# A change to a kernel

A Trainium2 kernel in Tile for eight cores. Each change is traced through the code before it is run; then its result is given, and at the end why.

## The inputs

From the reference program:

~~~python
kernel_name = 'mk_prb_d1_jaxref_r8_33caee'
~~~

The reference program's inputs, by name, type and shape, before any split over the cores:

~~~text
L0_attn_x: bfloat16 [1, 2048, 128]
L0_attn_Wq: bfloat16 [128, 128]
L0_attn_bq: bfloat16 [128]
L0_attn_Wk: bfloat16 [128, 128]
L0_attn_bk: bfloat16 [128]
L0_attn_Wv: bfloat16 [128, 128]
L0_attn_bv: bfloat16 [128]
L0_attn_Wo: bfloat16 [128, 128]
L0_attn_bo: bfloat16 [128]
L0_attn_U: bfloat16 [8, 8]
L0_attn_V: bfloat16 [8, 8]
L0_ffn_Wqkv: bfloat16 [6, 128, 3072]
L0_ffn_q_scale: bfloat16 [6, 64]
L0_ffn_k_scale: bfloat16 [6, 64]
L0_ffn_Wo: bfloat16 [6, 1024, 128]
L0_ffn_ln_g: bfloat16 [6, 128]
L0_ffn_ln_b: bfloat16 [6, 128]
L0_ffn_W1: bfloat16 [6, 128, 682]
L0_ffn_b1: bfloat16 [6, 682]
L0_ffn_W2: bfloat16 [6, 341, 128]
L0_ffn_b2: bfloat16 [6, 128]
~~~

## The kernel

This version passes the check below.

~~~python
import numpy as np
import ml_dtypes
from concourse import mybir
import concourse.bass as bass
F32 = mybir.dt.float32
BF = mybir.dt.bfloat16
I32 = mybir.dt.int32
AF = mybir.ActivationFunctionType
ALU = mybir.AluOpType
AX = mybir.AxisListType
PSUM = bass.MemoryType.PSUM
GRP = [list(range(8))]
NEG = -1.0e30
NL = 6
ORDER0 = ("bbbbvsvbsh" "aabbaabbahhvbbvaabbvhvaah"
          "BsaaBBsBBvsBaasBvsABsBpsAAsAAsAMAMAMA")
ORDER = ("bMbMbMbMvvbh" "aabbaabbEahEhvEbbvaaEbbEvhMMEaaMvh"
         "BEaaBBMEBBvEMBaaMBvMABEBpMXAAMMXAXAMXAMXMXAXAXA")
FORDER = "fffEEEEfff"
_SH = ("core_a", "core_b", "hbm")
def input_shard_spec():
    return {
        "L0_attn_Wq": (_SH, None),
        "L0_attn_bq": (_SH,),
        "L0_attn_Wk": (_SH, None),
        "L0_attn_bk": (_SH,),
        "L0_attn_Wv": (_SH, None),
    }
class _Pack:
    def __init__(self):
        self.n = 0
        self.parts = []
        self.loc = {}
    def add(self, name, arr):
        arr = np.asarray(arr, np.float32)
        full = np.zeros((128, arr.shape[1]), np.float32)
        full[: arr.shape[0]] = arr
        self.loc[name] = (self.n, arr.shape[1])
        self.parts.append(full)
        self.n += arr.shape[1]
    def array(self):
        return np.concatenate(self.parts, 1)
def _consts():
    b = _Pack()
    p = np.arange(128)
    b.add("ident", np.eye(128))
    q = p % 32
    kk = np.arange(64)
    ok = (kk[None] >= q[:, None]) & (kk[None] <= q[:, None] + 32)
    b.add("maskS", np.where(ok, 0.0, NEG))
    b.add("cmat", np.eye(128) - 1.0 / 128)
    b.add("ones", np.ones((128, 2)) / 128.0)
    b.add("bones", np.stack([p < 64, p >= 64], 1))
    R = np.zeros((8, 128))
    R[p % 8, p] = 1
    b.add("R", R)
    b.add("bmask", (p[:, None] // 8) == (np.arange(128)[None] // 8))
    bm2 = np.zeros((16, 4, 3, 8))
    for g in range(4):
        if g % 2 == 0:
            bm2[g * 4:g * 4 + 8, g] = 1
    b.add("bm2", bm2.reshape(16, -1))
    f = _Pack()
    half = np.arange(0, 64, 2.0)
    inv = 1.0 / 10000.0 ** (half / 64)
    base = (half + 25.6) / 89.6
    base = np.concatenate([base, base])
    inv = np.concatenate([inv, inv])
    sgn = np.where(np.arange(64) < 32, -1.0, 1.0)
    tb = np.zeros((128, 3, 4, 64))
    for t in range(3):
        pos = (p + 128 * t) if t < 2 else (p % 32 - 32)
        ang = pos[:, None] * inv[None]
        sc = base[None] ** (pos[:, None] / 16.0)
        tb[:, t, 0] = np.cos(ang) * sc * 8.0
        tb[:, t, 1] = np.cos(ang) / sc
        tb[:, t, 2] = sgn * np.sin(ang) * sc * 8.0
        tb[:, t, 3] = sgn * np.sin(ang) / sc
    f.add("tb", tb.reshape(128, -1))
    r = p % 32
    nm = np.zeros((128, 4))
    nm[:, 0] = np.where((r >= 17) & (r < 25), -1.0, 0.0)
    nm[:, 1] = np.where((r >= 9) & (r < 17), -1.0, 0.0)
    nm[:, 2] = (r == 0)
    f.add("nm", nm)
    cores = []
    for c in range(8):
        k = _Pack()
        okc = ok.copy()
        if c == 0:
            okc[:32, :32] = False
        k.add("maskS0", np.where(okc, 0.0, NEG))
        sx = np.zeros((128, 8, 128))
        if c > 0:
            sx[:, c - 1] = np.eye(128)
        k.add("selx", sx.reshape(128, -1))
        k.add("flag", np.full((128, 2), float(c > 0)))
        cores.append(k.array())
    return b, f, k.loc, np.stack(cores)
def kernel(tc, ins, outs):
    nc = tc.nc
    V, S, G, T = nc.vector, nc.scalar, nc.gpsimd, nc.tensor
    x = ins["L0_attn_x"][0]
    out = outs[0][0]
    bp, fp, kloc, karr = _consts()
    bt = nc.inline_tensor(bp.array().astype(ml_dtypes.bfloat16), name="cst_b")
    ft = nc.inline_tensor(fp.array().astype(np.float32), name="cst_f")
    idt = nc.inline_tensor(np.eye(128).astype(np.float32), name="cst_i")
    kt = nc.inline_tensor(karr.astype(ml_dtypes.bfloat16), name="cst_k")
    pid = nc.partition_id()
    prv = (pid + 7) % 8
    from contextlib import ExitStack
    with ExitStack() as es:
        es.enter_context(tc.manual_schedule(engines={mybir.EngineType.PE}))
        cp = es.enter_context(tc.tile_pool(name="cst", bufs=1))
        wp = es.enter_context(tc.tile_pool(name="wts", bufs=1))
        sp = es.enter_context(tc.tile_pool(name="work", bufs=2))
        sp1 = es.enter_context(tc.tile_pool(name="work1", bufs=1))
        ap_ = es.enter_context(tc.tile_pool(name="awork", bufs=2))
        pb = es.enter_context(tc.tile_pool(name="psb", bufs=4, space=PSUM))
        pa = es.enter_context(tc.tile_pool(name="psa", bufs=1, space=PSUM))
        def bank(nm):
            return pb.tile([128, 512], F32, name=nm, tag="b")
        def bankb(nm):
            return pb.tile([128, 1024], BF, name=nm, tag="b")
        cb = cp.tile([128, bp.n], BF, name="cb")
        cf = cp.tile([128, fp.n], F32, name="cf")
        ck = cp.tile([128, karr.shape[2]], BF, name="ck")
        xo = cp.tile([128, 2, 128], BF, name="xo")
        xh = cp.tile([64, 128], BF, name="xh")
        xo2 = cp.tile([128, 2, 128], BF, name="xo2")
        idf = cp.tile([128, 128], F32, name="idf")
        nc.sync.dma_start(out=xo[:], in_=x[bass.ds(pid * 256, 256), :].rearrange("(t p) c -> p t c", p=128))
        nc.sync.dma_start(out=xh[:], in_=x[bass.ds(prv * 256 + 192, 64), :])
        nc.scalar.dma_start(out=idf[:], in_=idt[:, :])
        nc.scalar.dma_start(out=cb[:], in_=bt[:, :])
        def C(n, rows=128):
            o, w = bp.loc[n]
            return cb[0:rows, o:o + w]
        def CF(n, rows=128):
            o, w = fp.loc[n]
            return cf[0:rows, o:o + w]
        def CK(n):
            o, w = kloc[n]
            return ck[:, o:o + w]
        ident, identf = C("ident"), idf[:]
        Wqkv = [wp.tile([128, 3072], BF, name=f"wqkv{l}", tag="wqkv", bufs=2) for l in range(NL)]
        Wo = [wp.tile([128, 8, 128], BF, name=f"wo{l}") for l in range(NL)]
        W1 = [wp.tile([128, 682], BF, name=f"w1{l}") for l in range(NL)]
        W2 = [wp.tile([128, 3, 128], BF, name=f"w2{l}") for l in range(NL)]
        cols = wp.tile([128, 12, NL], BF, name="cols")
        sct = wp.tile([128, NL, 2, 64], BF, name="sct")
        ZQ = [wp.tile([128, 2, 512], BF, name=f"ZQ{g}") for g in range(4)]
        zv = wp.tile([128, 16, 2, 128], BF, name="zv")
        G.memset(cols[:], 0.0)
        G.memset(zv[:], 0.0)
        G.memset(zv[:, :, 0, 8:9], 1.0)
        G.memset(zv[:, :, 1, 40:41], 1.0)
        for g in range(4):
            G.memset(ZQ[g][0:64, 1, :], 0.0)
            G.memset(ZQ[g][64:128, 0, :], 0.0)
        SZ = [128, 128, 85]
        def load_w(l):
            if l == 0:
                for c in (0, 1, 2):
                    nc.sync.dma_start(out=Wqkv[l][:, c * 1024:c * 1024 + 1024], in_=ins["L0_ffn_Wqkv"][l, :, c * 1024:c * 1024 + 1024])
            else:
                nc.sync.dma_start(out=Wqkv[l][:], in_=ins["L0_ffn_Wqkv"][l])
        def load_r(l):
            nc.sync.dma_start(out=Wo[l][:], in_=ins["L0_ffn_Wo"][l].rearrange("(c p) o -> p c o", p=128))
            nc.sync.dma_start(out=W1[l][:], in_=ins["L0_ffn_W1"][l])
            nc.sync.dma_start(out=W2[l][:, 0:2, :], in_=ins["L0_ffn_W2"][l, 0:256, :].rearrange("(c p) o -> p c o", p=128))
            nc.sync.dma_start(out=W2[l][0:85, 2, :], in_=ins["L0_ffn_W2"][l, 256:341, :])
        def load_small():
            for j, n in ((0, "q"), (1, "k")):
                src = ins[f"L0_ffn_{n}_scale"][:, :].unsqueeze(0)
                nc.sync.dma_start(out=sct[:, :, j, :], in_=src.to_broadcast([128, NL, 64]))
        def load_cols():
            for i in range(2):
                for c in range(3):
                    o = 341 * i + 128 * c
                    nc.sync.dma_start(out=cols[0:SZ[c], 3 * i + c, :], in_=ins["L0_ffn_b1"][:, o:o + SZ[c]].rearrange("l p -> p l"))
            for i, n in enumerate(("ln_g", "ln_b", "b2")):
                nc.sync.dma_start(out=cols[:, 6 + i, :], in_=ins["L0_ffn_" + n].rearrange("l p -> p l"))
        wq = wp.tile([16, 3, 128], BF, name="wq")
        bqk = wp.tile([16, 2], BF, name="bqk")
        uv = wp.tile([8, 2, 8], BF, name="uv")
        wof = wp.tile([128, 128], BF, name="wof")
        bcol = wp.tile([128, 2], BF, name="bcol")
        def load_a():
            for i, n in enumerate(("Wq", "Wk", "Wv")):
                nc.scalar.dma_start(out=wq[:, i, :], in_=ins["L0_attn_" + n][:, :])
            nc.scalar.dma_start(out=bqk[:, 0:1], in_=ins["L0_attn_bq"][:].unsqueeze(1))
            nc.scalar.dma_start(out=bqk[:, 1:2], in_=ins["L0_attn_bk"][:].unsqueeze(1))
            nc.scalar.dma_start(out=uv[:, 0, :], in_=ins["L0_attn_U"][:, :])
            nc.scalar.dma_start(out=uv[:, 1, :], in_=ins["L0_attn_V"][:, :])
        def load_a2():
            nc.sync.dma_start(out=wof[:], in_=ins["L0_attn_Wo"][:, :])
            nc.sync.dma_start(out=bcol[:, 0:1], in_=ins["L0_attn_bv"][:].unsqueeze(1))
            nc.sync.dma_start(out=bcol[:, 1:2], in_=ins["L0_attn_bo"][:].unsqueeze(1))
        load_w(0)
        nc.sync.dma_start(out=cf[:], in_=ft[:, :])
        nc.sync.dma_start(out=ck[:], in_=kt[bass.ds(pid, 1)].rearrange("o p f -> (o p) f"))
        load_small()
        load_a()
        load_r(0)
        load_w(1)
        load_cols()
        load_a2()
        for l in range(1, NL):
            load_r(l)
        for l in range(2, NL):
            load_w(l)
        nc.sync.dma_start(out=xo2[:], in_=x[bass.ds(pid * 256, 256), :].rearrange("(p t) c -> p t c", t=2))
        def rsqrt(dst, s, np_, n, nm, tg="", E=None):
            E = E or V
            y = sp.tile([128, n], F32, name=f"rsy{nm}", tag=f"rsy{n}{tg}")
            t = sp.tile([128, n], F32, name=f"rst{nm}", tag=f"rst{n}{tg}")
            E.tensor_scalar(y[0:np_].bitcast(I32), s.bitcast(I32), -0.5, float(0x5F3759DF), op0=ALU.mult, op1=ALU.add)
            if E is G:
                for i in range(2):
                    G.tensor_tensor(t[0:np_], y[0:np_], y[0:np_], op=ALU.mult)
                    G.tensor_tensor(t[0:np_], t[0:np_], s, op=ALU.mult)
                    G.tensor_scalar(t[0:np_], t[0:np_], -0.5, 1.5, op0=ALU.mult, op1=ALU.add)
                    G.tensor_tensor(dst if i == 1 else y[0:np_], t[0:np_], y[0:np_], op=ALU.mult)
                return
            for i in range(2):
                E.scalar_tensor_tensor(t[0:np_], y[0:np_], -0.5, y[0:np_], op0=ALU.mult, op1=ALU.mult)
                E.tensor_tensor(t[0:np_], t[0:np_], s, op=ALU.mult)
                E.scalar_tensor_tensor(dst if i == 1 else y[0:np_], t[0:np_], 1.5, y[0:np_], op0=ALU.add, op1=ALU.mult)
        def ln_tok(src, np_, n, dst, nm):
            mv = sp.tile([128, n, 2], F32, name=f"mv{nm}", tag=f"mv{nm}")
            st = sp.tile([128, n, 6], F32, name=f"st{nm}", tag=f"st{nm}")
            for i in range(n):
                V.bn_stats(st[0:np_, i, :], src[0:np_, i, :])
                V.bn_aggr(mv[0:np_, i, :], st[0:np_, i, :])
            ve = sp.tile([128, n], F32, name=f"ve{nm}", tag=f"ve{nm}")
            rs = sp.tile([128, n], F32, name=f"rr{nm}", tag=f"rr{nm}")
            V.tensor_scalar(ve[0:np_], mv[0:np_, :, 1], 1e-5, None, op0=ALU.add)
            rsqrt(rs[0:np_], ve[0:np_], np_, n, nm, nm, V)
            for i in range(n):
                V.tensor_scalar(dst[0:np_, i, :], src[0:np_, i, :], mv[0:np_, i, 0:1], rs[0:np_, i:i + 1], op0=ALU.subtract, op1=ALU.mult)
        wmt = cp.tile([128, 512], BF, name="wmt")
        V.memset(wmt[:], 1.0)
        def warm(n, after=None):
            with ExitStack() as ws:
                ws.enter_context(tc.high_priority(-3000))
                wb = pa.tile([128, 512], F32, name="wb", tag="ax", bufs=3)
                for _ in range(n):
                    T.matmul(wb[:], wmt[:, 0:128], wmt[:], start=True, stop=True)
        warm(14)
        xno = cp.tile([128, 2, 128], F32, name="xno")
        ln_tok(xo, 128, 2, xno, "o")
        xhv = xh[:].unsqueeze(1)
        xnh = cp.tile([64, 1, 128], F32, name="xnh")
        ln_tok(xhv, 64, 1, xnh, "h")
        xT = sp.tile([128, 256], F32, name="xT0", tag="xT")
        p0 = bank("p0")
        for t in range(2):
            T.transpose(p0[:, t * 128:t * 128 + 128], xno[:, t, :], identf)
        warm(6, T.transpose(p0[:, 256:320], xnh[:, 0, :], idf[0:64, 0:64]).ins)
        V.tensor_copy(xT[:], p0[:, 0:256])
        flag = cp.tile([128, 1], F32, name="flagf")
        V.tensor_copy(flag[:], CK("flag")[:, 0:1])
        hx0 = sp.tile([128, 34], F32, name="hx0")
        V.tensor_scalar(hx0[:, 0:33], p0[:, 256 + 31:256 + 64], flag[:], None, op0=ALU.mult)
        xg = wp.tile([128, 8, 512], BF, name="xg")
        xs_ = cp.tile([128, 512], BF, name="xhl")
        V.tensor_copy(xs_[:, 0:256], p0[:, 0:256])
        V.tensor_tensor(xs_[:, 256:512], p0[:, 0:256], xs_[:, 0:256], op=ALU.subtract)
        with tc.collective(replica_groups=GRP, shared_outs=[xg[:]], sems=1) as cc:
            (recv,) = cc.sems
            cc.remote_dma_broadcast_einops(xg[:], xs_[:], remote_sem=recv, repeat="R p f -> S p R f")
            cc.wait_inc(recv, 16, acquire=[xg[:]])
        colf = cp.tile([128, 12, NL], F32, name="colf")
        b1f = cp.tile([128, 6, NL], F32, name="b1f")
        tabs = []
        for l in range(NL):
            tb = wp.tile([128, 3, 4, 64], BF, name=f"tb{l}")
            E = V if l == 0 else G
            tbc = CF("tb").rearrange("p (t j c) -> p t j c", t=3, j=4)
            E.tensor_tensor(tb[:, :, 0:2, :], tbc[:, :, 0:2, :], sct[:, l].unsqueeze(1).to_broadcast([128, 3, 2, 64]), op=ALU.mult)
            for i in range(2):
                E.tensor_tensor(tb[:, :, 2:4, 32 * i:32 * i + 32], tbc[:, :, 2:4, 32 * i:32 * i + 32],
                                sct[:, l, :, 32 - 32 * i:64 - 32 * i].unsqueeze(1).to_broadcast([128, 3, 2, 32]), op=ALU.mult)
            tabs.append(tb)
        def prep_b1():
            V.tensor_copy(colf[:], cols[:])
            V.tensor_copy(b1f[:], colf[:, 0:6, :])
            b1p = bank("b1p")
            for l in range(NL):
                for i in range(6):
                    off = 341 * (i // 3) + 128 * (i % 3)
                    n = SZ[i % 3]
                    T.matmul(b1p[0:n, l * 6 + i:l * 6 + i + 1], W1[l][:, off:off + n], cols[:, 7, l:l + 1], start=True, stop=True)
            for i in range(6):
                n = SZ[i % 3]
                pv_ = b1p[0:n, 0:36].rearrange("p (l i) -> p l i", l=NL)[:, :, i]
                V.tensor_tensor(b1f[0:n, i, :], pv_, colf[0:n, i, :], op=ALU.add)
        def exchange(mine, n, nm):
            return exchange_b(exchange_a(mine, n, nm), n, nm)
        def exchange_a(mine, n, nm):
            ev = sp.tile([128, 8, n], BF, name=f"ev{nm}", tag=f"ev{n}")
            with tc.collective(replica_groups=GRP, shared_outs=[ev[:]], sems=1) as cc:
                (recv,) = cc.sems
                cc.remote_dma_broadcast_einops(ev[:], mine[:], remote_sem=recv, repeat="R p f -> S p R f")
                cc.wait_inc(recv, 16, acquire=[ev[:]])
            return ev
        def exchange_b(ev, n, nm):
            hx = bank(f"hx{nm}")
            sx = CK("selx").rearrange("p (r c) -> p r c", r=8)
            for r in range(8):
                gate[nm[0]] = T.matmul(hx[:, 0:n], sx[:, r, :], ev[:, r, :], start=(r == 0), stop=(r == 7)).ins
            return hx
        def abank(nm):
            return pa.tile([128, 512], F32, name=nm, tag="ax", bufs=3)
        def amax(nm):
            return pa.tile([128, 512], F32, name=nm, tag="ax", bufs=3)
        wu = sp1.tile([128, 128], BF, name="wu")
        bvf = sp1.tile([128, 2], F32, name="bvf")
        YN = wp.tile([128, 16, 16], BF, name="YN")
        ZK = wp.tile([128, 2048], BF, name="ZK")
        BU = sp1.tile([128, 16, 8], BF, name="BU")
        BV = sp1.tile([128, 16, 8], BF, name="BV")
        def a_setup():
            pr = abank("prep")
            T.matmul(pr[:, 0:16], C("R", 8), uv[:].rearrange("p a b -> p (a b)"), start=True, stop=True)
            rep = sp1.tile([128, 2, 8], BF, name="rep")
            V.tensor_copy(rep[:], pr[:, 0:16].rearrange("p (a b) -> p a b", a=2))
            bm = C("bmask").rearrange("p (h r) -> p h r", h=16)
            V.tensor_tensor(BU[:], bm, rep[:, 0, :].unsqueeze(1).to_broadcast([128, 16, 8]), op=ALU.mult)
            V.tensor_tensor(BV[:], bm, rep[:, 1, :].unsqueeze(1).to_broadcast([128, 16, 8]), op=ALU.mult)
            BV2 = sp1.tile([16, 4, 32], BF, name="BV2")
            V.memset(BV2[:], 0.0)
            V.tensor_tensor(BV2[:, :, 1:25].rearrange("p g (i r) -> p g i r", i=3),
                            C("bm2", 16).rearrange("p (g i r) -> p g i r", g=4, i=3),
                            rep[0:16, 1, :].unsqueeze(1).unsqueeze(1).to_broadcast([16, 4, 3, 8]), op=ALU.mult)
            BV2f = BV2[:].rearrange("p g r -> p (g r)")
            yield
            pr2 = abank("prep2")
            T.matmul(pr2[:, 0:128], wq[:, 0, :], BV2f, start=True, stop=True)
            T.matmul(pr2[:, 128:256], wq[:, 1, :], BV2f, start=True, stop=True)
            T.matmul(pr2[:, 256:272], wq[:, 2, :], BV[0:16, 0:2, :].rearrange("p h r -> p (h r)"), start=True, stop=True)
            T.matmul(pr2[:, 280:281], BV2f, bqk[:, 0:1], start=True, stop=True)
            T.matmul(pr2[:, 281:282], BV2f, bqk[:, 1:2], start=True, stop=True)
            wz = sp1.tile([128, 2, 272], BF, name="wz")
            V.tensor_copy(wz[:, 0, :], pr2[:, 0:272])
            V.tensor_tensor(wz[:, 1, :], pr2[:, 0:272], wz[:, 0, :], op=ALU.subtract)
            zb = sp1.tile([128, 2], F32, name="zb")
            sq8 = float(1.0 / np.sqrt(np.float32(8.0)))
            V.tensor_scalar(zb[:, 0:1], pr2[:, 280:281], sq8, None, op0=ALU.mult)
            V.tensor_tensor(zb[:, 1:2], pr2[:, 281:282], CF("nm")[:, 2:3], op=ALU.add)
            yield
            for g in range(4):
                gs = slice(g * 512, g * 512 + 512)
                xhi_g = xg[:, 2 * g:2 * g + 2, 0:256]
                xlo_g = xg[:, 2 * g:2 * g + 2, 256:512]
                for qk in range(2):
                    pz = abank("pz")[:]
                    wsl = slice(qk * 128, qk * 128 + 128)
                    T.matmul(pz, wz[:, 0, wsl], xhi_g, start=True, stop=False)
                    T.matmul(pz, wz[:, 1, wsl], xhi_g, start=False, stop=False)
                    T.matmul(pz, wz[:, 0, wsl], xlo_g, start=False, stop=True)
                    zf = ap_.tile([128, 512], F32, name=f"zf{qk}{g}", tag="zf", bufs=1)
                    S.activation(zf[:], pz, AF.Identity, bias=zb[:, qk:qk + 1], scale=(sq8 if qk == 0 else 1.0))
                    zh = ap_.tile([128, 512], BF, name=f"zh{qk}{g}", tag="zh", bufs=1)
                    S.activation(zh[:], pz, AF.Identity, bias=zb[:, qk:qk + 1], scale=(sq8 if qk == 0 else 1.0))
                    if qk == 0:
                        for h in range(2):
                            r = slice(64 * h, 64 * h + 64)
                            V.scalar_tensor_tensor(ZQ[g][r, h, :], zh[r, :], CF("nm")[r, qk:qk + 1], zf[r, :], op0=ALU.mult, op1=ALU.add)
                    else:
                        V.scalar_tensor_tensor(ZK[:, gs], zh[:], CF("nm")[:, qk:qk + 1], zf[:], op0=ALU.mult, op1=ALU.add)
                yield
            pvz = abank("pvz")
            for t in range(16):
                T.matmul(pvz[:, t * 16:t * 16 + 16], xg[:, t // 2, (t % 2) * 128:(t % 2) * 128 + 128], wz[:, 0, 256:272], start=True, stop=True)
            for h in range(2):
                V.tensor_copy(zv[:, :, h, 32 * h:32 * h + 8], pvz[:, 0:256].rearrange("p (t h r) -> p t h r", t=16, h=2)[:, :, h])
            yield
        def a_oproj():
            pw1 = abank("pw1")
            pwt = pw1[:].bitcast(BF)
            T.transpose(pwt[:, 0:128], wof[:], ident)
            woT = sp1.tile([128, 128], BF, name="woT")
            V.tensor_copy(woT[:], pwt[:, 0:128])
            yield
            pw2 = abank("pw2")
            T.matmul(pw2[:, 0:128], BU[:].rearrange("p h r -> p (h r)"), woT[:], start=True, stop=True)
            T.matmul(pw2[:, 128:129], BV[:].rearrange("p h r -> p (h r)"), bcol[:, 0:1], start=True, stop=True)
            T.matmul(pw2[:, 129:130], ident, bcol[:, 1:2], start=True, stop=True)
            V.tensor_copy(wu[:], pw2[:, 0:128])
            V.tensor_copy(bvf[:, 0:1], pw2[:, 128:129])
            V.tensor_copy(bvf[:, 1:2], pw2[:, 129:130])
            yield
        nmbs = {}
        enext = [0]
        tail = [False]
        def a_pass1(qc):
            mp = ap_.tile([128, 2, 4, 4], F32, name=f"mp{qc}", tag="mp")
            for qt in range(4):
                for kc in range(4):
                    if tail[0]:
                        ps2 = [amax("ps0"), amax("ps1")]
                        for h in range(2):
                            r = slice(64 * h, 64 * h + 64)
                            T.matmul(ps2[h][:], ZQ[qc][r, h, qt * 128:qt * 128 + 128], ZK[r, kc * 512:kc * 512 + 512], start=True, stop=True)
                        for h in range(2):
                            V.tensor_reduce(mp[:, h, qt, kc:kc + 1], ps2[h][:], axis=AX.X, op=ALU.max)
                        yield
                        continue
                    for h in range(2):
                        ps = amax("ps")
                        T.matmul(ps[:], ZQ[qc][:, h, qt * 128:qt * 128 + 128], ZK[:, kc * 512:kc * 512 + 512], start=True, stop=True)
                        V.tensor_reduce(mp[:, h, qt, kc:kc + 1], ps[:], axis=AX.X, op=ALU.max)
                        yield
            nm_ = ap_.tile([128, 2, 4], F32, name=f"nm{qc}", tag="nm")
            V.tensor_reduce(nm_[:], mp[:], axis=AX.X, op=ALU.max, negate=True)
            nmb = ap_.tile([128, 8], BF, name=f"nmb{qc}", tag="nmb")
            V.tensor_copy(nmb[:], nm_[:].rearrange("p h q -> p (h q)"))
            nmbs[qc] = nmb
        def a_pass2(qc):
            nmb = nmbs[qc]
            pm = abank("pm")
            for h in range(2):
                for qt in range(4):
                    T.matmul(pm[64 * h:64 * h + 1, qt * 128:qt * 128 + 128], nmb[:, h * 4 + qt:h * 4 + qt + 1], ident, start=True, stop=True)
            for h in range(2):
                S.copy(ZQ[qc][64 * h:64 * h + 1, h, :], pm[64 * h:64 * h + 1, :])
            yield
            yield
            pv_ = pa.tile([128, 512], F32, name="pv", tag="av", bufs=1)
            prev = []
            def flush():
                kc, h, PA = prev.pop(0)
                T.matmul(pv_[:], zv[:, kc, h, :], PA[:], start=(kc == 0 and h == 0), stop=(kc == 15 and h == 1), skip_group_check=True)
            for kc in range(16):
                if tail[0]:
                    pes = [bank("pe0"), bank("pe1")]
                    PAs = [ap_.tile([128, 512], BF, name=f"PA{qc}{kc}{h}", tag="PA", bufs=6) for h in range(2)]
                    for h in range(2):
                        r = slice(64 * h, 64 * h + 64)
                        T.matmul(pes[h][:], ZK[r, kc * 128:kc * 128 + 128], ZQ[qc][r, h, :], start=True, stop=True)
                    for h in range(2):
                        S.activation(PAs[h][:], pes[h][:], AF.Exp)
                    while len(prev) > 2:
                        flush()
                    for h in range(2):
                        prev.append((kc, h, PAs[h]))
                    yield
                    continue
                for h in range(2):
                    if len(prev) == 3:
                        flush()
                    pe = abank("pe")
                    T.matmul(pe[:], ZK[:, kc * 128:kc * 128 + 128], ZQ[qc][:, h, :], start=True, stop=True)
                    PA = ap_.tile([128, 512], BF, name=f"PA{qc}{kc}{h}", tag="PA", bufs=6)
                    S.activation(PA[:], pe[:], AF.Exp)
                    prev.append((kc, h, PA))
                    yield
            while len(prev) > 1:
                flush()
            yield
            flush()
            ys = ap_.tile([64, 512], F32, name=f"ys{qc}", tag="ys")
            S.copy(ys[:], pv_[0:64, :])
            enext[0] = qc + 1
            yield
            pyt = abank("pyt")
            for qt in range(4):
                T.transpose(pyt[:, qt * 64:qt * 64 + 64], ys[:, qt * 128:qt * 128 + 128], idf[0:64, 0:64])
            pv4 = pyt[:, 0:256].rearrange("p (q h r) -> p q h r", q=4, h=2)
            rdy = ap_.tile([128, 4, 2], F32, name=f"rdy{qc}", tag="rdy")
            V.reciprocal(rdy[:], pv4[:, :, :, 8])
            V.tensor_tensor(YN[:, qc * 4:qc * 4 + 4, :].rearrange("p q (h r) -> p q h r", h=2), pv4[:, :, :, 0:8],
                            rdy[:].unsqueeze(3).to_broadcast([128, 4, 2, 8]), op=ALU.mult)
        done = {"s": 0, "M": 0}
        def s_all():
            yield from a_setup()
            done["s"] = 1
        def m_all():
            for qc in range(4):
                yield from a_pass1(qc)
                done["M"] = qc + 1
        def e_all():
            for qc in range(4):
                while done["M"] <= qc:
                    next(gens["M"], None)
                yield from a_pass2(qc)
        gens = {"s": s_all(), "M": m_all(), "E": e_all()}
        epos = [0]
        seg = []
        def pull(kd):
            if not done["s"]:
                kd = "s"
            elif kd == "s":
                kd = "M"
            elif kd in "EX" and done["M"] <= enext[0]:
                if kd == "E":
                    return
                kd = "M"
            if kd in "EX":
                kd = "E"
                epos[0] += 1
            next(gens[kd], None)
        gate = {}
        for l in range(NL):
            if l > 0:
                pay = sp.tile([128, 34], BF, name=f"pay{l}", tag="pay")
                V.tensor_copy(pay[:], xT[:, 222:256])
                eva = exchange_a(pay, 34, f"a{l}")
            xs = sp.tile([128, 288], BF, name=f"xs{l}", tag="xs")
            V.tensor_copy(xs[0:64, 160:288], xT[0:64, 128:256])
            S.copy(xs[64:128, 160:288], xT[64:128, 127:255])
            V.tensor_copy(xs[0:64, 32:160], xT[0:64, 0:128])
            S.copy(xs[64:128, 33:160], xT[64:128, 0:127])
            W = Wqkv[l]
            kT = sp.tile([128, 8, 288], BF, name=f"kT{l}", tag="kT", bufs=1)
            qT = sp.tile([128, 8, 256], BF, name=f"qT{l}", tag="qT", bufs=1)
            xn2 = sp.tile([128, 256], F32, name=f"x2{l}", tag="xT")
            VW = [sp.tile([128, 4, 512], BF, name=f"vw{l}{t}", tag=f"vw{t}") for t in range(2)]
            tb = tabs[l]
            Wv = W[:, 2048:3072].rearrange("p (i e f) -> p i e f", i=4, e=2)
            def vwin(t, w):
                pvw = bank("pvw")
                for par in range(2):
                    T.matmul(pvw[64 * par:64 * par + 64, :], xs[:, t * 128 + 32 * w:t * 128 + 32 * w + 64], Wv[:, :, par, :], start=True, stop=True)
                S.copy(VW[t][:, w, :], pvw[:])
            def vals():
                for t, w in ((1, 3), (1, 2), (1, 1), (1, 0), (0, 3), (0, 2), (0, 1), (0, 0)):
                    vwin(t, w)
                    yield
            def halo():
                if l == 0:
                    hx = hx0
                else:
                    hx = exchange_b(eva, 34, f"a{l}")[:, 1:34]
                S.copy(xs[0:64, 0:32], hx[0:64, 1:33])
                S.copy(xs[64:128, 0:33], hx[64:128, 0:33])
                yield
                ph = bank("ph")
                for c in range(8):
                    T.matmul(ph[:, c * 32:c * 32 + 32], W[:, 1024 + c * 128:1024 + c * 128 + 128], xs[:, 0:32], start=True, stop=True)
                sqh = sp.tile([128, 8, 32], BF, name=f"sqh{l}", tag="sqh")
                S.activation(sqh[:], ph[:, 0:256].rearrange("p (c k) -> p c k", c=8), AF.Square)
                yield
                ssh = bank("ssh")
                for c in range(8):
                    g, j = c // 2, c % 2
                    T.matmul(ssh[32 * g:32 * g + 32, 2 * j:2 * j + 2], sqh[:, c, :], C("bones"), start=True, stop=True)
                kvh = bank("kvh")
                for g in range(4):
                    T.matmul(kvh[32 * g:32 * g + 32, 0:256], xs[:, 0:32], W[:, 1024 + g * 256:1024 + g * 256 + 256], start=True, stop=True)
                ssv = sp.tile([128, 4], F32, name=f"ssv{l}", tag="ssv4")
                V.tensor_scalar(ssv[:], ssh[:, 0:4], 1e-24, None, op0=ALU.max)
                rsh = sp.tile([128, 4], F32, name=f"rsh{l}", tag="rsh")
                rsqrt(rsh[:], ssv[:], 128, 4, f"h{l}", E=G)
                khn = sp.tile([128, 4, 64], BF, name=f"khn{l}", tag="khn")
                V.tensor_tensor(khn[:], kvh[:, 0:256].rearrange("p (h c) -> p h c", h=4), rsh[:].unsqueeze(2).to_broadcast([128, 4, 64]), op=ALU.mult)
                yield
                khc = sp.tile([128, 4, 64], BF, name=f"khc{l}", tag="khc")
                khs = sp.tile([128, 4, 64], BF, name=f"khs{l}", tag="khs")
                G.tensor_tensor(khc[:], khn[:], tb[:, 2, 1, :].unsqueeze(1).to_broadcast([128, 4, 64]), op=ALU.mult)
                for i in range(2):
                    G.tensor_tensor(khs[:, :, 32 * i:32 * i + 32], khn[:, :, 32 - 32 * i:64 - 32 * i],
                                    tb[:, 2, 3, 32 * i:32 * i + 32].unsqueeze(1).to_broadcast([128, 4, 32]), op=ALU.mult)
                yield
                kth = bank("kth")
                for j in range(2):
                    T.matmul(kth[:, j * 128:j * 128 + 128], khc[:, 2 * j:2 * j + 2, :], ident, start=True, stop=False)
                    T.matmul(kth[:, j * 128:j * 128 + 128], khs[:, 2 * j:2 * j + 2, :], ident, start=False, stop=True)
                S.copy(kT[:, :, 0:32].rearrange("p (g j) k -> p j g k", j=2), kth[:, 0:256].rearrange("p (j g k) -> p j g k", j=2, g=4))
            def qk(t):
                xt = xs[:, 32 + t * 128:160 + t * 128]
                sq = sp.tile([128, 16, 128], BF, name=f"sq{l}{t}", tag="sq")
                for b4 in range(4):
                    pr = bank("pr")
                    for i in range(4):
                        c = b4 * 4 + i
                        gate["pr"] = T.matmul(pr[:, i * 128:i * 128 + 128], W[:, c * 128:c * 128 + 128], xt, start=True, stop=True).ins
                    S.activation(sq[:, b4 * 4:b4 * 4 + 4, :], pr[:].rearrange("p (c k) -> p c k", c=4), AF.Square)
                    yield
                ss = bank("ss")
                for c in range(16):
                    gate["ss"] = T.matmul(ss[:, 2 * c:2 * c + 2], sq[:, c, :], C("bones"), start=True, stop=True).ins
                ssv = sp.tile([128, 32], F32, name=f"sv{l}{t}", tag="ssv32")
                V.tensor_scalar(ssv[:], ss[:, 0:32], 1e-24, None, op0=ALU.max)
                rs = sp.tile([128, 32], F32, name=f"rs{l}{t}", tag="rs32")
                rsqrt(rs[:], ssv[:], 128, 32, f"{l}{t}")
                yield
                qn = sp.tile([128, 32, 64], BF, name=f"qn{l}{t}", tag="qn")
                qc = sp.tile([128, 32, 64], BF, name=f"qc{l}{t}", tag="qc")
                qs = sp.tile([128, 32, 64], BF, name=f"qs{l}{t}", tag="qs")
                def rope(j):
                    hs = slice(16 * j, 16 * j + 16)
                    for b4 in (2 * j, 2 * j + 1):
                        pq = bank("pq")
                        T.matmul(pq[:], xt, W[:, b4 * 512:b4 * 512 + 512], start=True, stop=True)
                        V.tensor_tensor(qn[:, b4 * 8:b4 * 8 + 8, :], pq[:].rearrange("p (h c) -> p h c", h=8),
                                        rs[:, b4 * 8:b4 * 8 + 8].unsqueeze(2).to_broadcast([128, 8, 64]), op=ALU.mult)
                        if b4 % 2 == 0:
                            yield
                    V.tensor_tensor(qc[:, hs, :], qn[:, hs, :], tb[:, t, j, :].unsqueeze(1).to_broadcast([128, 16, 64]), op=ALU.mult)
                    for i in range(2):
                        (G if j == 0 else V).tensor_tensor(qs[:, hs, 32 * i:32 * i + 32], qn[:, hs, 32 - 32 * i:64 - 32 * i],
                                        tb[:, t, 2 + j, 32 * i:32 * i + 32].unsqueeze(1).to_broadcast([128, 16, 32]), op=ALU.mult)
                    yield
                def flip(j):
                    for b4 in (2 * j, 2 * j + 1):
                        pt = bank("pt")
                        for i in range(4):
                            c = b4 * 4 + i
                            T.matmul(pt[:, i * 128:i * 128 + 128], qc[:, 2 * c:2 * c + 2, :], ident, start=True, stop=False)
                            T.matmul(pt[:, i * 128:i * 128 + 128], qs[:, 2 * c:2 * c + 2, :], ident, start=False, stop=True)
                        src = pt[:].rearrange("p (c k) -> p c k", c=4)
                        if b4 < 2:
                            S.copy(qT[:, b4 * 4:b4 * 4 + 4, t * 128:t * 128 + 128], src)
                        else:
                            S.copy(kT[:, b4 * 4 - 8:b4 * 4 - 4, 32 + t * 128:160 + t * 128], src)
                        yield
                if t == 1:
                    yield from rope(0)
                    yield from rope(1)
                    yield from flip(0)
                    yield from flip(1)
                else:
                    yield from rope(1)
                    yield from flip(1)
                    yield from rope(0)
                    yield from flip(0)
            OT = sp.tile([128, 8, 256], BF, name=f"OT{l}", tag="OT", bufs=1)
            def att(t):
                Sp = [bank("S0"), bank("S1")]
                mS = CK("maskS0") if t == 0 else C("maskS")
                for par in range(2):
                    T.matmul(Sp[par][:], ident, mS.unsqueeze(1).to_broadcast([128, 8, 64]), start=True, stop=False, skip_group_check=True)
                for j in range(8):
                    for w in range(4):
                        for par in range(2):
                            r = slice(par * 64, par * 64 + 64)
                            a0 = t * 128 + 32 * w
                            gate["s"] = T.matmul(Sp[par][32 * w:32 * w + 32, j * 64:j * 64 + 64], qT[r, j, a0:a0 + 32], kT[r, j, a0:a0 + 64],
                                     start=False, stop=False, skip_group_check=True).ins
                ng = sp.tile([128, 2, 8], BF, name=f"ng{l}{t}", tag="ng")
                for par in range(2):
                    V.tensor_reduce(ng[:, par, :], Sp[par][:].rearrange("p (j k) -> p j k", j=8), axis=AX.X, op=ALU.max, negate=True)
                yield
                P = sp.tile([128, 2, 8, 64], BF, name=f"P{l}{t}", tag="P")
                PT = sp.tile([128, 2, 4, 128], BF, name=f"PT{l}{t}", tag="PT")
                for par in range(2):
                    T.matmul(Sp[par][:], ident, ng[:, par, :].unsqueeze(2).to_broadcast([128, 8, 64]), start=False, stop=True, skip_group_check=True)
                    S.activation(P[:, par], Sp[par][:].rearrange("p (j k) -> p j k", j=8), AF.Exp)
                    yield
                pp = bankb("pp")
                for par in range(2):
                    for i in range(4):
                        T.transpose(pp[:, par * 512 + i * 128:par * 512 + i * 128 + 128], P[:, par, 2 * i:2 * i + 2, :].rearrange("p e k -> p (e k)"), ident)
                    src = pp[:, par * 512:par * 512 + 512].rearrange("p (i q) -> p i q", i=4)
                    S.copy(PT[:, par], src)
                    yield
                On = sp.tile([128, 16, 64], BF, name=f"On{l}{t}", tag="On")
                rD = sp.tile([128, 16], F32, name=f"rD{l}{t}", tag="rD")
                pd = bank("pd")
                pdv = pd[:, 0:16].rearrange("p (i e a) -> p i e a", i=4, e=2)
                for par in range(2):
                    for i in range(4):
                        T.matmul(pdv[:, i, :, par], PT[:, par, i, :], C("bones"), start=True, stop=True)
                V.reciprocal(rD[:], pd[:, 0:16])
                po = [bank("po0"), bank("po1")]
                for par in range(2):
                    for i in range(4):
                        for w in range(4):
                            for e in range(2):
                                r = slice(e * 64, e * 64 + 64)
                                T.matmul(po[e][w * 32:w * 32 + 32, (2 * i + par) * 64:(2 * i + par) * 64 + 64], PT[r, par, i, w * 32:w * 32 + 32],
                                         VW[t][r, w, (2 * i + par) * 64:(2 * i + par) * 64 + 64], start=True, stop=True)
                yield
                pot = bankb("pot")
                OTv = OT[:].rearrange("p (i e) q -> p e i q", e=2)
                for e in range(2):
                    V.tensor_tensor(On[:].rearrange("p (i e a) c -> p e i a c", e=2, a=2)[:, e], po[e][:].rearrange("p (i a c) -> p i a c", i=4, a=2),
                                    rD[:].rearrange("p (i e a) -> p e i a", e=2, a=2)[:, e].unsqueeze(3).to_broadcast([128, 4, 2, 64]), op=ALU.mult)
                    for i in range(4):
                        h = 4 * i + 2 * e
                        T.transpose(pot[:, e * 512 + i * 128:e * 512 + i * 128 + 128], On[:, h:h + 2, :].rearrange("p a c -> p (a c)"), ident)
                    S.copy(OTv[:, e, :, t * 128:t * 128 + 128], pot[:, e * 512:e * 512 + 512].rearrange("p (i q) -> p i q", i=4))
                    yield
                py = bank("py")
                for ci, c in enumerate((0, 2, 4, 6, 1, 3, 5, 7)):
                    T.matmul(py[:, 0:128], Wo[l][:, c, :], OT[:, c, t * 128:t * 128 + 128], start=(ci == 0), stop=(ci == 7))
                gate["v"] = V.tensor_tensor(xn2[:, t * 128:t * 128 + 128], py[:, 0:128], xT[:, t * 128:t * 128 + 128], op=ALU.add).ins
                yield
            def run(order, g):
                for ch in order:
                    if ch in "EMXs":
                        pull(ch)
                    else:
                        next(g[ch], None)
            xn3 = sp.tile([128, 256], F32, name=f"x3{l}", tag="xT")
            def ffn():
                pay2 = sp.tile([128, 2], BF, name=f"payb{l}", tag="payb")
                V.tensor_copy(pay2[:], xn2[:, 254:256])
                evb = exchange_a(pay2, 2, f"b{l}")
                yield
                xf = sp.tile([128, 256], BF, name=f"xf{l}", tag="xf")
                V.tensor_copy(xf[0:64, :], xn2[0:64, :])
                V.tensor_copy(xf[64:128, 1:256], xn2[64:128, 0:255])
                yield
                hx2 = exchange_b(evb, 2, f"b{l}")
                V.tensor_copy(xf[64:128, 0:1], hx2[64:128, 1:2])
                pdd = bank("pdd")
                warm(1, T.matmul(pdd[:, 0:256], C("cmat"), xf[:], start=True, stop=True).ins)
                dq = sp.tile([128, 256], BF, name=f"dq{l}", tag="dq")
                S.activation(dq[:], pdd[:, 0:256], AF.Square)
                ds = sp.tile([128, 256], BF, name=f"ds{l}", tag="ds")
                S.copy(ds[:], pdd[:, 0:256])
                yield
                pvr = bank("pvr")
                for t in range(2):
                    wi = T.matmul(pvr[:, t:t + 1], dq[:, t * 128:t * 128 + 128], C("ones")[:, 0:1], start=True, stop=True).ins
                warm(1, wi)
                vv = sp.tile([128, 2], F32, name=f"vv{l}", tag="vv")
                V.tensor_scalar(vv[:], pvr[:, 0:2], 1e-5, None, op0=ALU.add)
                rr = sp.tile([128, 2], F32, name=f"rrf{l}", tag="rrf")
                rsqrt(rr[:], vv[:], 128, 2, f"f{l}")
                yield
                prb = bank("prb")
                for t in range(2):
                    mi = T.matmul(prb[:, t * 128:t * 128 + 128], rr[:, t:t + 1].to_broadcast([128, 128]), identf, start=True, stop=True).ins
                xnf = sp.tile([128, 256], BF, name=f"xnf{l}", tag="xnf")
                V.scalar_tensor_tensor(xnf[:], ds[:], colf[:, 6, l:l + 1], prb[:, 0:256], op0=ALU.mult, op1=ALU.mult)
                yield
                us = []
                pz = []
                for i in range(3):
                    n = SZ[i]
                    pz_ = bank("pz")
                    T.matmul(pz_[0:n, 0:256], W1[l][:, 341 + 128 * i:341 + 128 * i + n], xnf[:], start=True, stop=True)
                    wi = T.matmul(pz_[0:n, 256:512], W1[l][:, 128 * i:128 * i + n], xnf[:], start=True, stop=True).ins
                    ge = sp.tile([128, 256], BF, name=f"ge{l}{i}", tag=f"ge{i}")
                    S.activation(ge[0:n, :], pz_[0:n, 0:256], AF.Gelu, bias=b1f[0:n, 3 + i, l:l + 1])
                    u = sp.tile([128, 256], BF, name=f"u{l}{i}", tag=f"u{i}")
                    V.scalar_tensor_tensor(u[0:n, :], pz_[0:n, 256:512], b1f[0:n, i, l:l + 1], ge[0:n, :], op0=ALU.add, op1=ALU.mult)
                    us.append(u)
                yield
                warm(2, wi)
                dm = sp.tile([1, 2], F32, name=f"dm{l}", tag="dm")
                S.activation(dm[:, 0:1], ge[0:1, 0:1], AF.Exp, scale=0.0)
                pw = bank("pw")
                for i in range(3):
                    n = SZ[i]
                    mi = T.matmul(pw[:, 0:256], W2[l][0:n, i, :], us[i][0:n, :], start=(i == 0), stop=(i == 2))
                V.scalar_tensor_tensor(xn3[:], pw[:, 0:256], colf[:, 8, l:l + 1], xn2[:], op0=ALU.add, op1=ALU.add)
                yield
            gf = ffn()
            run(ORDER0 if l == 0 else ORDER, dict(a=qk(0), b=qk(1), h=halo(), v=vals(), A=att(0), B=att(1), p=gf))
            if l == 0:
                prep_b1()
            if l == 1:
                for _ in a_oproj():
                    pass
            run(FORDER, dict(p=gf, f=gf))
            for _ in gf:
                pass
            xT = xn3
        fin = sp1.tile([128, 256], F32, name="fin")
        V.tensor_scalar(fin[:], xT[:], bvf[:, 1:2], None, op0=ALU.add)
        pt2 = bank("pt2")
        for t in range(2):
            T.transpose(pt2[:, t * 128:t * 128 + 128], fin[:].rearrange("c (p t) -> c t p", t=2)[:, t], identf)
        base = sp1.tile([128, 256], F32, name="base")
        V.tensor_tensor(base[:], pt2[:, 0:256], xo2[:].rearrange("p t c -> p (t c)"), op=ALU.add)
        tail[0] = True
        for i in range(140):
            pull("E")
            pull("M")
        for _ in gens["E"]:
            pass
        YR = wp.tile([128, 8, 32], BF, name="YR")
        from concourse.kernels.custom_comms.mesh import tile_mesh_alltoall_device
        tile_mesh_alltoall_device(tc, YR[:], YN[:].rearrange("p (s t) c -> p s (t c)", s=8), replica_groups=GRP)
        yT = sp1.tile([128, 256], BF, name="yT")
        for t in range(2):
            yc = sp1.tile([128, 8, 16], BF, name=f"yc{t}")
            V.tensor_copy(yc[:], YR[:, :, t * 16:t * 16 + 16])
            pyb = bankb("pyb")
            T.transpose(pyb[:, 0:128], yc[:].rearrange("p r c -> p (r c)"), ident)
            S.activation(yT[:, t * 128:t * 128 + 128], pyb[:, 0:128], AF.Identity, bias=bvf[:, 0:1])
        pf = bank("pf")
        for t in range(2):
            T.matmul(pf[:, t * 128:t * 128 + 128], yT[:].rearrange("c (p t) -> c t p", t=2)[:, t], wu[:], start=True, stop=True)
        fo = sp1.tile([128, 256], BF, name="fo")
        V.tensor_tensor(fo[:], pf[:, 0:256], base[:], op=ALU.add)
        ev = sp1.tile([128, 8, 256], BF, name="evf")
        with tc.collective(replica_groups=GRP, shared_outs=[ev[:]], sems=1) as cc:
            (recv,) = cc.sems
            cc.remote_dma_broadcast_einops(ev[:], fo[:], remote_sem=recv, repeat="R p f -> S p R f")
            cc.wait_inc(recv, 16, acquire=[ev[:]])
        nc.sync.dma_start(out=out[:, :].rearrange("(r p t) c -> p r (t c)", r=8, t=2), in_=ev[:])
~~~

## The check

Each version is built for the chip and then run in the instruction-level simulator with its race detector on. The run must end, and the outputs must be finite and agree with the reference within bounds. A version can fail by a data race, a semaphore race, a deadlock, NaN or inf, wrong values, a read of memory that it has not written, or a refusal by the build. The simulator fills memory that was never written with NaN and refuses most reads of bytes that still belong to an earlier tile. Tile gives a tile its slot at its first write; tiles of one tag take their slots in the order in which the code first writes them, while other ready work may be reordered; a deadlock over slots is found when the kernel is built.

## Change 1, to the kernel above

~~~diff
--- before.py
+++ after.py
@@ -14,9 +14,9 @@
 NL = 6
 ORDER0 = ("bbbbvsvbsh" "aabbaabbahhvbbvaabbvhvaah"
           "BsaaBBsBBvsBaasBvsABsBpsAAsAAsAMAMAMA")
-ORDER = ("bMbMbMbMvvbh" "aabbaabbEahEhvEbbvaaEbbEvhMMEaaMvh"
-         "BEaaBBMEBBvEMBaaMBvMABEBpMXAAMMXAXAMXAMXMXAXAXA")
-FORDER = "fffEEEEfff"
+ORDER = ("bMbMbMbMvvbh" "aabbaabbahEhvEbbvaabbEvhMMaaMvh"
+         "BEaaBBEBBvMBaaMBvMABBpMXAAMMXAXAMXAXAXAXA")
+FORDER = "ffEfEEEEEfff"
 _SH = ("core_a", "core_b", "hbm")
 def input_shard_spec():
     return {
~~~

### Trace

1. The diff has two hunks in effect.
 - `ORDER` (layers 1 to 5) loses some `E`, `M` and `X` letters. These only choose when `pull` advances `gens["s"]`, `gens["M"]` and `gens["E"]`, which use PSUM tags `ax` (3) and `av` (1) and SBUF tags `PA`, `nmb`, `mp`, `ys`.
 - `FORDER` becomes `ffEfEEEEEfff`: two more `E`, one between the second and third `f`.

2. Did a letter of the layer's own work move or vanish? Without E/M/X, the second string reads `aabbaabb a hh v bb v aa bb v h aa v h` before and after. The third reads `B aa BB BB v B aa B v A BB p` and then eight `A`, both times. The counts are b 13, a 13, h 5, v 8, A 9, B 9. `qk` yields 4+1+8 = 13, `halo` needs 5 (four yields and a tail), `vals` 8, `att` 1+2+2+1+2+1 = 9. Every generator completes in the same relative order, so `kT`, `qT`, `VW` and `OT` are written before use.

3. `ffn` has 7 yields, and one `p` plus six `f` make 7. That is unchanged, and the closing `for _ in gf` exhausts it.

4. Layer 0: `ORDER0` is unchanged. Its 11 `s` pulls use 8 to finish `s_all` (7 yields plus the end). The other 3 become M, and `MAMAMA` makes 6. The `FORDER` pulls find `done["M"] <= enext[0]` (0 <= 0) and return, so the extra E letters do nothing here.

5. Could M now outrun E and overrun `nmb` or `mp` (2 buffers each)? Each new layer gives 14 M, 7 X and 11 E (5+6). A pass-1 block is 32 steps, and `done` rises on M pulls 33, 65 and 97.
 - Layer 1: E returns and X becomes M, so M reaches 6+21 = 27.
 - Layer 2: M 31 after the first string, then `MM` gives 33, so `done["M"]`=1. From there 2 E, 7 X and 6 E run: M 41, E 15.
 - Layer 3: M 55, E 33.
 - Layer 4: E reaches 36, where `enext[0] = qc + 1` gives 1, and two E letters return. M 65 sets `done` to 2 at the `M` before `ABB`. The seven X and six E then run: M 69, E 49.
 - Layer 5: M 83, E 67.
 Block 0's `nmb` is read in E's first step, in layer 2, so `nmb` for block 2 is written after block 0's reads are in program order. The slot question closes.

6. The tail starts in the middle of a pair; is that handled? M at 83 is 19 steps into block 2, so it resumes at `h=1` in the ordinary form and then meets `if tail[0]`. Seven yields remain, and the eighth pull sets `done` to 3. Each `mp[:, h, qt, kc:kc + 1]` is still written once.

7. E at 67 is step 31 of block 1: two opening yields, then 29 halves, so kc=14, h=0 is done. It resumes at h=1, flushes one at `len(prev) == 3`, and appends to 3. At kc=15 the tail form writes two more `PA`: five live of six. It flushes to 2 and appends to 4. Later full tail passes hold 4+2 = 6, exactly `bufs=6`, and the next `flush` needs only tiles already written. `start` falls on kc 0, h 0 and `stop` on kc 15, h 1. The order is kept, so the accumulation in `pv_` is complete.

8. Zero padding: the ordinary matmul contracts 128 rows with the other half of `ZQ[qc][:, h, :]` zero, and the tail contracts 64 rows. The sums agree wherever the switch falls. The tail's two row tiles write separate PSUM tiles, so the row-tile collision the Trainium skill's PSUM page warns of does not arise.

9. Could the new E between `f` steps block PE, whose order is manual? An ordinary E uses `abank("pe")`, read by `AF.Exp` in the same step; `warm` tiles are written and released. `ax` is not held across a yield. `pv_` alone stays open, in its own `av` bank, so no other group's `first_mm` clears its bits. `ffn` has finished issuing uses of `hx2`, `pdd` and `pvr` at their yields, and E does not use tag `b` before the tail.

10. Does everything finish? The 140 rounds, then `for _ in gens["E"]`, drain all four blocks, with `e_all` advancing M itself if needed. All of `YN` is written before the all-to-all. Exchanges keep their order on every core.

11. The riskiest point is the changed entry into the tail, closed by the `if tail[0]` test at each kc and six `PA` slots. No fault was found; the forecast is a pass.

Verdict before the run: it passes the check (chance of passing: 93 in 100).

### Result

The version passed the check.

## Why change 1 passed

A near version read memory that it had not written, or went out of bounds:

~~~text
concourse.bass_interp.WorkerFailure: Worker process crashed during simulation: 1 (exit code 1), 2 (exit code 1), 3 (exit code 1), 4 (exit code 1), 5 (exit code 1), 6 (exit code 1), 7 (exit code 1), 8 (exit code 1)
Worker 1 raised RuntimeError: Attempt to read data for sbuf tensor x21_1334 (id: 168) accessed memory that's potentially conflicting with
- x20_360 (line 520, id: 86)
(The other workers' errors are in this exception's `raised`, and on stderr.)
~~~

From that version to this one:

~~~diff
--- before.py
+++ after.py
@@ -16,5 +16,5 @@
           "BsaaBBsBBvsBaasBvsABsBpsAAsAAsAMAMAMA")
 ORDER = ("bMbMbMbMvvbh" "aabbaabbahEhvEbbvaabbEvhMMaaMvh"
-         "BEaaBBEBBvMBaaMBvMABBpMXAAMMXAXAMXAXAXA")
+         "BEaaBBEBBvMBaaMBvMABBpMXAAMMXAXAMXAXAXAXA")
 FORDER = "ffEfEEEEEfff"
 _SH = ("core_a", "core_b", "hbm")
~~~

The likeliest place to break was the count of `A` letters in `ORDER`. `att(0)` has nine yields (1+2+2+1+2+1), and only its ninth advance reaches `py` and the write of `xn2[:, 0:128]`. Nothing drains `att(0)` after `run`; only `gf` gets a closing loop. The passing string has one `A` in `MABBp` and eight after `p`, nine in all.

The near version's third string has one `XA` fewer, so eight `A`. The ninth advance never happens in layer 1; layer 0 uses `ORDER0`, which has nine. `x21` then has only columns 128:256, from `att(1)`.

Tag `xT` has two buffers, first written in the order `xT0`, `x20`, `x30`, `x21`, so `x21` takes the slot of `x20`. Its columns 0:128 still hold that tile's bytes, the pair in the message. The message does not name the reading line; likely it is `V.tensor_copy(xf[0:64, :], xn2[0:64, :])`, the first read of those columns.

The deciding rule is the check's refusal to read bytes of an earlier tile, seen in the message; the missing write follows from the code. The missing `X` only delays one pull in each of layers 1 to 5, which the tail loop would make up.

The trace in hindsight. The forecast was right. Step 2 decided it: it recounted the layer's own letters against the yields, `A` 9 against nine advances of `att`, and that is the count the near version breaks. One number is false: step 5 puts the third rise of `done["M"]` at M pull 97, which holds only for the ordinary form. The tail form takes both halves in one pull, so the rise comes on the eighth pull after 83, which is pull 91, as step 6 counts it; the slot argument is not affected. Recounted: 14 M, 7 X and 11 E per layer; `done["M"]` rising at pulls 33, 65 and 91; M 83 and E 67 entering the tail; five and then six `PA` tiles. Step 11 named the tail entry as the riskiest place; the near run shows the `A` count to be the closer edge, which step 2 had already closed. The pass settles the doubts of steps 6, 7 and 9 in the simulator only; no chip run is shown.

To carry over. When a string of letters drives generators that nothing drains afterwards, count each letter against the advances its generator needs to reach its last write, here nine `A` for the `xn2[:, 0:128]` write.
